# A change to a kernel

A Trainium2 kernel in raw Bass. Each change is traced through the code before it is run; then its result is given, and at the end why.

## The inputs

From the reference program:

~~~python
kernel_name = 'mk_cond_resid_d2_seqx_r4_56b5e0'
_drawn_inputs = setup_inputs
def setup_inputs(seed: int=0):
    np.random.seed(seed)
    _w = jnp.asarray
    def _rec_inputs():
        import jax
        import jax.numpy as jnp
        _rk = jax.random.key(seed)
        x = -0.000125 + 0.9999 * jax.random.normal(jax.random.fold_in(_rk, 1), (128, 64, 512), jnp.float32)
        _lenS = 64 - jax.random.randint(jax.random.fold_in(_rk, 7), (128,), 0, max(1, 64 // 4) + 1, jnp.int32)
        _lenS2 = 64 - jax.random.randint(jax.random.fold_in(_rk, 8), (128,), 0, max(1, 64 // 4) + 1, jnp.int32)
        cond_2048 = 0.000782532 + 0.100527 * jax.random.normal(jax.random.fold_in(_rk, 11), (128, 512), jnp.float32)
        return (x, cond_2048)
    x, cond_2048 = _rec_inputs()
    def _L0_cond_setup():
        import jax, jax.numpy as jnp
        import numpy as np
        key = jax.random.key(seed)
        k1, k2, k3 = jax.random.split(key, 3)
        B, L, D, K = (4, 1024, 512, 4)
        x = jax.random.normal(k1, (B, L, D), dtype=jnp.float32)
        w = jax.random.normal(k2, (K, 1, D), dtype=jnp.float32) * 0.1
        b = jax.random.normal(k3, (D,), dtype=jnp.float32) * 0.1
        return {'x': x, 'w': w, 'b': b}
    _L0_cond_all = _L0_cond_setup()
    _L0_cond_in = {k: v for k, v in _L0_cond_all.items() if k in ('b',)}
    del _L0_cond_all
    def _L1_cond_setup():
        import jax, jax.numpy as jnp
        import numpy as np
        B, T, D = (16, 128, 512)
        key = jax.random.key(seed)
        k0, k1, k2, k3 = jax.random.split(key, 4)
        scale = 1.0 / np.sqrt(D)
        return {'initial_state': jax.random.normal(k0, (B, D), jnp.float32), 'inputs': jax.random.normal(k1, (B, T, D), jnp.float32), 'W_ih': jax.random.normal(k2, (D, 3 * D), jnp.float32) * scale, 'W_hh': jax.random.normal(k3, (D, 3 * D), jnp.float32) * scale, 'b_ih': jnp.zeros((3 * D,), jnp.float32), 'b_hh': jnp.zeros((3 * D,), jnp.float32)}
    _L1_cond_all = _L1_cond_setup()
    _L1_cond_in = {k: v for k, v in _L1_cond_all.items() if k in ('W_ih', 'W_hh', 'b_ih', 'b_hh')}
    del _L1_cond_all
    return {'x': x, 'cond_2048': cond_2048, 'L0_cond_b': _L0_cond_in['b'], 'L1_cond_W_ih': _L1_cond_in['W_ih'], 'L1_cond_W_hh': _L1_cond_in['W_hh'], 'L1_cond_b_ih': _L1_cond_in['b_ih'], 'L1_cond_b_hh': _L1_cond_in['b_hh']}
def setup_inputs(seed=0):
    import zlib
    import numpy as np
    out = dict(_drawn_inputs(seed))
    spreads = {'L1_cond_b_ih': (0.0, 0.1), 'L1_cond_b_hh': (0.0, 0.272)}
    factors = {}
    for name, (base, spread) in spreads.items():
        noise = np.random.default_rng([zlib.crc32(name.encode()), seed]).standard_normal(out[name].shape)
        drawn = base * np.exp(spread * noise) if base else spread * noise
        out[name] = jnp.asarray(drawn.astype(out[name].dtype))
    for name, factor in factors.items():
        out[name] = (out[name] * factor).astype(out[name].dtype)
    return out
~~~

## The kernel

This version passes the check below.

~~~python
from contextlib import ExitStack
import concourse.bass as bass
from concourse import mybir
P = 128
F32 = mybir.dt.float32
F32R = mybir.dt.float32r
ALU = mybir.AluOpType
ACT = mybir.ActivationFunctionType
KW = 4
RING = 4
SLICE = 32
PIECE = 8
BANK = 512
def conv_residual_gru(
    nc: bass.Bass,
    x: bass.AP,
    taps: bass.AP,
    conv_b: bass.AP,
    w_ih: bass.AP,
    w_hh: bass.AP,
    b_ih: bass.AP,
    b_hh: bass.AP,
    out: bass.AP,
):
    B, T, D = x.shape
    K = taps.shape[0]
    NG = w_ih.shape[1]
    assert B == P and 2 * T == P and NG == 3 * D and D == BANK and K >= T and taps.shape[1] == D
    KB = D // P
    CH = D // (2 * P)
    GROUPS = P // SLICE
    PIECES = SLICE // PIECE
    NPIECE = CH * GROUPS * PIECES
    BPAIRS = BANK // P
    NBANK = CH * P // BPAIRS
    PBANKS = PIECE // BPAIRS
    STRIPS = P // SLICE
    def x_strip(k, q):
        c, g = k // 2, k % 2 * 2 + q // 2
        return c * 2 * P + q % 2 * P + g * SLICE
    R, Z, N = 0, D, 2 * D
    tap_rows = nc.dram_tensor("tap_rows", [2 * T, D], F32, kind="Internal").ap()
    xres = nc.dram_tensor("xres", [CH * GROUPS, B, T, 2 * SLICE], F32, kind="Internal").ap()
    BASE = 2048
    top = [BASE]
    def place(name, cols, dtype=F32, parts=P):
        t = nc.alloc_sbuf_tensor_at(name, [parts, cols], dtype, offset=top[0])
        top[0] += cols * KW
        return t
    x_at = top[0]
    x_sb = [place(f"x_sb{c}", B * P) for c in range(CH)]
    toep_at = top[0]
    toep = [place(f"toep{c}", T * P) for c in range(CH)]
    diag = [place(f"diag{n}", PIECE * P) for n in range(2)]
    stage_at = top[0]
    stage = place("stage", T * 2 * SLICE)
    conv_bias = place("conv_bias", D)
    ident = place("ident", P)
    assert top[0] <= nc.SBUF_PARTITION_SIZE_BYTES - 64
    top[0] = stage_at
    lag0 = place("lag0", D, parts=1)
    zeros = place("zeros", D, parts=T)
    hi, lo, raw = [], [], []
    for c, name in enumerate(("ih", "hh")):
        top[0] = x_at + c * B * P * KW
        hi.append(place(f"w_{name}_hi", KB * NG, F32R))
        lo.append(place(f"w_{name}_lo", KB * NG, F32R))
        raw.append([place(f"w_{name}_raw{n}", NG) for n in range(2)])
        assert top[0] <= x_at + (c + 1) * B * P * KW
    top[0] = toep_at
    h = place("h", D)
    xt = [place(f"xt{n}", D) for n in range(RING)]
    out_t = [place(f"out_t{n}", D) for n in range(RING)]
    hT_hi, hT_lo, xT_hi, xT_lo = (place(n, D, F32R) for n in ("hT_hi", "hT_lo", "xT_hi", "xT_lo"))
    pre_r, pre_z, r, z, n_gate = (place(n, D) for n in ("pre_r", "pre_z", "r", "z", "n_gate"))
    new_h, new_x, reset_h, pre_n = (place(n, D) for n in ("new_h", "new_x", "reset_h", "pre_n"))
    h_less_n, z_part = place("h_less_n", D), place("z_part", D)
    bias_ih, bias_hh, bias_rz = place("bias_ih", NG), place("bias_hh", NG), place("bias_rz", 2 * D)
    assert top[0] <= toep_at + CH * T * P * KW
    ctx = ExitStack()
    with ctx:
        bank = [ctx.enter_context(nc.psum_tensor(f"bank{n}", [P, BANK], F32)) for n in range(8)]
        ps_r, ps_z, ps_in, ps_hn, ps_xT, ps_hT = bank[:6]
        def sem(name):
            return ctx.enter_context(nc.semaphore(name))
        lag0_loaded = sem("lag0_loaded")
        lag0_plus_one = sem("lag0_plus_one")
        zeros_set = sem("zeros_set")
        tap_rows_stored = sem("tap_rows_stored")
        x_loaded = [sem(f"x_loaded{c}") for c in range(CH)]
        toep_loaded = [sem(f"toep_loaded{c}") for c in range(CH)]
        bias_loaded = sem("bias_loaded")
        diag_zeroed = sem("diag_zeroed")
        ident_set = sem("ident_set")
        diag_ready = sem("diag_ready")
        conv_done = sem("conv_done")
        stage_ready = sem("stage_ready")
        xres_stored = sem("xres_stored")
        raw_loaded = [[sem(f"raw_loaded{c}{n}") for n in range(2)] for c in range(2)]
        w_hi_ready = sem("w_hi_ready")
        w_lo_ready = sem("w_lo_ready")
        h0_loaded = sem("h0_loaded")
        gate_bias_loaded = sem("gate_bias_loaded")
        bias_rz_ready = sem("bias_rz_ready")
        xt_loaded = [sem(f"xt_loaded{n}") for n in range(RING)]
        xT_done = sem("xT_done")
        xT_hi_ready = sem("xT_hi_ready")
        xT_lo_ready = sem("xT_lo_ready")
        hT_done = sem("hT_done")
        hT_hi_ready = sem("hT_hi_ready")
        hT_lo_ready = sem("hT_lo_ready")
        gi_done = sem("gi_done")
        gh_r_done = sem("gh_r_done")
        gh_n_done = sem("gh_n_done")
        gh_z_done = sem("gh_z_done")
        new_x_ready = sem("new_x_ready")
        pre_r_ready = sem("pre_r_ready")
        r_ready = sem("r_ready")
        new_h_ready = sem("new_h_ready")
        reset_h_ready = sem("reset_h_ready")
        pre_n_ready = sem("pre_n_ready")
        n_ready = sem("n_ready")
        h_less_n_ready = sem("h_less_n_ready")
        pre_z_ready = sem("pre_z_ready")
        z_ready = sem("z_ready")
        z_part_ready = sem("z_part_ready")
        h_ready = sem("h_ready")
        out_ready = sem("out_ready")
        out_stored = [sem(f"out_stored{n}") for n in range(RING)]
        ROUNDS = T // RING
        assert T % RING == 0 and ROUNDS >= 3
        def rounds(eng, first, body):
            if first:
                for u in range(RING):
                    body(0, u)
            with eng.Fori(1 if first else 0, ROUNDS - 1) as i:
                for u in range(RING):
                    body(i, u)
            for u in range(RING):
                body(ROUNDS - 1, u)
        def last(i, u):
            return not isinstance(i, bass.RuntimeValue) and i == ROUNDS - 1 and u == RING - 1
        block = ctx.enter_context(nc.Block())
        @block.sync
        def _(sp):
            for c in range(CH):
                for half in range(2):
                    ch = (2 * c + half) * P
                    sp.dma_start(
                        x_sb[c][half * T:(half + 1) * T, :].rearrange("s (b i) -> s b i", b=B),
                        x[:, :, ch:ch + P].rearrange("b s i -> s b i"),
                    ).then_inc(x_loaded[c], 16)
            for g in range(CH * GROUPS):
                sp.wait_ge(stage_ready, (g + 1) * NBANK // (CH * GROUPS))
                sp.dma_start(xres[g].rearrange("b u e -> b (u e)"), stage[:, :]).then_inc(xres_stored, 16)
            sp.wait_ge(xres_stored, 16 * CH * GROUPS)
            for t in range(RING):
                sp.dma_start(
                    xt[t][:, :].rearrange("b (g e) -> b g e", g=CH * GROUPS),
                    xres[:, :, T - 1 - t, :].rearrange("g b e -> b g e"),
                ).then_inc(xt_loaded[t], 16)
            def step(i, u):
                sp.wait_ge(out_ready, i * RING + u + 1)
                t = i * RING + u
                sp.dma_start(out[:, bass.ds(t, 1), :].rearrange("b o d -> b (o d)"),
                             out_t[u][:, :]).then_inc(out_stored[u], 16)
                if isinstance(i, bass.RuntimeValue) or i < ROUNDS - 1:
                    back = T - 1 - RING - u - i * RING
                    sp.dma_start(
                        xt[u][:, :].rearrange("b (g o e) -> b g o e", g=CH * GROUPS, o=1),
                        xres[:, :, bass.ds(back, 1), :].rearrange("g b o e -> b g o e"),
                    ).then_inc(xt_loaded[u], 16)
            rounds(sp, False, step)
            for u in range(RING):
                sp.wait_ge(out_stored[u], 16 * ROUNDS)
        @block.gpsimd
        def _(pool):
            nc.gpsimd.memset(zeros[:, :], 0.0).then_inc(zeros_set, 1)
            for n in range(2):
                nc.gpsimd.memset(diag[n][:, :], 0.0).then_inc(diag_zeroed, 1)
            nc.gpsimd.memset(ident[:, :], 0.0).then_inc(ident_set, 1)
            pool.wait_ge(ident_set, 1)
            nc.gpsimd.affine_select(out=ident[:, :], in_=ident[:, :], compare_op=ALU.not_equal, fill=1.0,
                                    base=0, pattern=[[-1, P]], channel_multiplier=1).then_inc(ident_set, 1)
        @block.scalar
        def _(act):
            act.dma_start(lag0[:, :], taps[K - 1:K, :]).then_inc(lag0_loaded, 16)
            act.dma_start(conv_bias[:, :], conv_b.partition_broadcast(P)).then_inc(bias_loaded, 16)
            act.dma_start(tap_rows[0:T - 1, :], taps[K - T:K - 1, :]).then_inc(tap_rows_stored, 16)
            act.wait_ge(zeros_set, 1)
            act.dma_start(tap_rows[T:2 * T, :], zeros[:, :]).then_inc(tap_rows_stored, 16)
            act.wait_ge(lag0_plus_one, 1)
            act.dma_start(tap_rows[T - 1:T, :], lag0[:, :]).then_inc(tap_rows_stored, 16)
            act.wait_ge(tap_rows_stored, 48)
            for c in range(CH):
                for half in range(2):
                    ch = (2 * c + half) * P
                    src = tap_rows[0:T, ch:ch + P]
                    src = bass.AP(src.tensor, src.offset, [[D, T], [D, T], [1, P]])
                    act.dma_start(toep[c][half * T:(half + 1) * T, :].rearrange("s (u i) -> s u i", u=T),
                                  src).then_inc(toep_loaded[c], 16)
            def load_weights(c, w, k):
                for q in range(STRIPS):
                    row = x_strip(k, q) if c == 0 else k * P + q * SLICE
                    act.dma_start(raw[c][k % 2][q * SLICE:(q + 1) * SLICE, :],
                                  w[row:row + SLICE, :]).then_inc(raw_loaded[c][k % 2], 16)
            def split_hi(c, w, k):
                act.wait_ge(raw_loaded[c][k % 2], 16 * STRIPS * (k // 2 + 1))
                for q in range(NG // BANK):
                    m = nc.scalar.activation(hi[c][:, k * NG + q * BANK:k * NG + (q + 1) * BANK],
                                             raw[c][k % 2][:, q * BANK:(q + 1) * BANK], ACT.Copy)
                m.then_inc(w_hi_ready, 1)
                if k + 2 < KB:
                    act.wait_ge(w_lo_ready, c * KB + k + 1)
                    load_weights(c, w, k + 2)
            act.wait_ge(diag_zeroed, 2)
            for p in range(NPIECE):
                c, i0 = p // (NPIECE // CH), p % (NPIECE // CH) * PIECE
                if p % (NPIECE // CH) == 0:
                    act.wait_ge(toep_loaded[c], 32)
                if p >= 2:
                    act.wait_ge(conv_done, (p - 1) * PBANKS)
                for half in range(2):
                    rows = slice(half * T, (half + 1) * T)
                    m = nc.scalar.activation(
                        diag[p % 2][rows, :].rearrange("s (i h u) -> s i h u", i=PIECE, h=2)[:, :, half, :],
                        toep[c][rows, :].rearrange("s (u i) -> s i u", u=T)[:, i0:i0 + PIECE, :], ACT.Copy)
                m.then_inc(diag_ready, 1)
                if p == NPIECE // 2 + 2:
                    for k in range(2):
                        load_weights(0, w_ih, k)
                if p >= NPIECE - KB:
                    split_hi(0, w_ih, p - (NPIECE - KB))
            act.wait_ge(conv_done, NBANK)
            for k in range(2):
                load_weights(1, w_hh, k)
            act.dma_start(h[:, :], taps).then_inc(h0_loaded, 16)
            act.dma_start(bias_ih[:, :], b_ih.partition_broadcast(P)).then_inc(gate_bias_loaded, 16)
            act.dma_start(bias_hh[:, :], b_hh.partition_broadcast(P)).then_inc(gate_bias_loaded, 16)
            for k in range(KB):
                split_hi(1, w_hh, k)
            act.wait_ge(hT_done, 1)
            nc.scalar.activation(hT_hi[:, :], ps_hT[:, :], ACT.Copy).then_inc(hT_hi_ready, 1)
            act.wait_ge(xT_done, 1)
            nc.scalar.activation(xT_hi[:, :], ps_xT[:, :], ACT.Copy).then_inc(xT_hi_ready, 1)
            def step(i, u):
                t = i * RING + u
                act.wait_ge(pre_r_ready, t + 1)
                nc.scalar.activation(r[:, :], pre_r[:, :], ACT.Sigmoid).then_inc(r_ready, 1)
                if not last(i, u):
                    act.wait_ge(xT_done, t + 2)
                    nc.scalar.activation(xT_hi[:, :], ps_xT[:, :], ACT.Copy).then_inc(xT_hi_ready, 1)
                act.wait_ge(pre_n_ready, t + 1)
                nc.scalar.activation(n_gate[:, :], pre_n[:, :], ACT.Tanh).then_inc(n_ready, 1)
                act.wait_ge(pre_z_ready, t + 1)
                nc.scalar.activation(z[:, :], pre_z[:, :], ACT.Sigmoid).then_inc(z_ready, 1)
                if not last(i, u):
                    act.wait_ge(hT_done, t + 2)
                    nc.scalar.activation(hT_hi[:, :], ps_hT[:, :], ACT.Copy).then_inc(hT_hi_ready, 1)
            rounds(act, False, step)
        @block.vector
        def _(dve):
            dve.wait_ge(lag0_loaded, 16)
            nc.vector.tensor_scalar_add(lag0[:, :], lag0[:, :], 1.0).then_inc(lag0_plus_one, 1)
            dve.wait_ge(bias_loaded, 16)
            def split_lo(c, k):
                dve.wait_ge(w_hi_ready, c * KB + k + 1)
                for q in range(NG // BANK):
                    cols = slice(k * NG + q * BANK, k * NG + (q + 1) * BANK)
                    m = nc.vector.tensor_tensor(lo[c][:, cols], raw[c][k % 2][:, q * BANK:(q + 1) * BANK],
                                                hi[c][:, cols].bitcast(F32), ALU.subtract)
                m.then_inc(w_lo_ready, 1)
            for m in range(NBANK):
                g, i0 = m // (NBANK // (CH * GROUPS)), m % (NBANK // (CH * GROUPS)) * BPAIRS
                c = g // GROUPS
                dve.wait_ge(conv_done, m + 1)
                if i0 == 0:
                    if g == 0:
                        dve.wait_ge(tap_rows_stored, 48)
                    else:
                        dve.wait_ge(xres_stored, 16 * g)
                ch = c * 2 * P + (g % GROUPS) * SLICE + i0
                bias = conv_bias[:, c * 2 * P:(c + 1) * 2 * P].rearrange("b (h i) -> b i h", h=2)
                i1 = (g % GROUPS) * SLICE + i0
                nc.vector.tensor_tensor(
                    stage[:, :].rearrange("b (u h i) -> b i h u", h=2, i=SLICE)[:, i0:i0 + BPAIRS],
                    bank[m % 8][:, :].rearrange("b (i h u) -> b i h u", i=BPAIRS, h=2),
                    bias[:, i1:i1 + BPAIRS, :].unsqueeze(3).to_broadcast([P, BPAIRS, 2, T]),
                    ALU.add,
                ).then_inc(stage_ready, 1)
                p, end = m // PBANKS, m % PBANKS == PBANKS - 1
                if p >= NPIECE - KB and end:
                    split_lo(0, p - (NPIECE - KB))
            for k in range(KB):
                split_lo(1, k)
            dve.wait_ge(gate_bias_loaded, 32)
            nc.vector.tensor_tensor(bias_rz[:, :], bias_ih[:, 0:N], bias_hh[:, 0:N],
                                    ALU.add).then_inc(bias_rz_ready, 1)
            dve.wait_ge(bias_rz_ready, 1)
            def low_part(lo_out, psum, hi_in, hi_ready, lo_ready, count):
                dve.wait_ge(hi_ready, count)
                nc.vector.tensor_tensor(lo_out[:, :], psum[:, :], hi_in[:, :].bitcast(F32),
                                        ALU.subtract).then_inc(lo_ready, 1)
            low_part(hT_lo, ps_hT, hT_hi, hT_hi_ready, hT_lo_ready, 1)
            low_part(xT_lo, ps_xT, xT_hi, xT_hi_ready, xT_lo_ready, 1)
            def step(i, u):
                t = i * RING + u
                dve.wait_ge(gi_done, t + 1)
                nc.vector.tensor_tensor(new_x[:, :], ps_in[:, :], bias_ih[:, N:NG], ALU.add).then_inc(new_x_ready, 1)
                dve.wait_ge(gh_r_done, t + 1)
                nc.vector.tensor_tensor(pre_r[:, :], ps_r[:, :], bias_rz[:, R:R + D], ALU.add).then_inc(pre_r_ready, 1)
                if not last(i, u):
                    low_part(xT_lo, ps_xT, xT_hi, xT_hi_ready, xT_lo_ready, t + 2)
                dve.wait_ge(gh_n_done, t + 1)
                nc.vector.tensor_tensor(new_h[:, :], ps_hn[:, :], bias_hh[:, N:NG], ALU.add).then_inc(new_h_ready, 1)
                dve.wait_ge(new_h_ready, t + 1)
                dve.wait_ge(r_ready, t + 1)
                nc.vector.tensor_tensor(reset_h[:, :], new_h[:, :], r[:, :], ALU.mult).then_inc(reset_h_ready, 1)
                dve.wait_ge(reset_h_ready, t + 1)
                nc.vector.tensor_tensor(pre_n[:, :], reset_h[:, :], new_x[:, :], ALU.add).then_inc(pre_n_ready, 1)
                dve.wait_ge(n_ready, t + 1)
                nc.vector.tensor_tensor(h_less_n[:, :], h[:, :], n_gate[:, :],
                                        ALU.subtract).then_inc(h_less_n_ready, 1)
                dve.wait_ge(gh_z_done, t + 1)
                nc.vector.tensor_tensor(pre_z[:, :], ps_z[:, :], bias_rz[:, Z:Z + D], ALU.add).then_inc(pre_z_ready, 1)
                dve.wait_ge(h_less_n_ready, t + 1)
                dve.wait_ge(z_ready, t + 1)
                nc.vector.tensor_tensor(z_part[:, :], z[:, :], h_less_n[:, :], ALU.mult).then_inc(z_part_ready, 1)
                dve.wait_ge(z_part_ready, t + 1)
                nc.vector.tensor_tensor(h[:, :], n_gate[:, :], z_part[:, :], ALU.add).then_inc(h_ready, 1)
                dve.wait_ge(h_ready, t + 1)
                if isinstance(i, bass.RuntimeValue) or i > 0:
                    dve.wait_ge(out_stored[u], 16 * i)
                for c in range(CH):
                    m = nc.vector.tensor_tensor(
                        out_t[u][:, c * 2 * P:(c + 1) * 2 * P].rearrange("b (h g i) -> b h g i", h=2, g=GROUPS),
                        xt[u][:, c * 2 * P:(c + 1) * 2 * P].rearrange("b (g h i) -> b h g i", h=2, g=GROUPS),
                        h[:, c * 2 * P:(c + 1) * 2 * P].rearrange("b (h g i) -> b h g i", h=2, g=GROUPS),
                        ALU.add)
                m.then_inc(out_ready, 1)
                if not last(i, u):
                    low_part(hT_lo, ps_hT, hT_hi, hT_hi_ready, hT_lo_ready, t + 2)
            dve.wait_ge(h0_loaded, 16)
            rounds(dve, True, step)
        @block.tensor
        def _(pe):
            for p in range(NPIECE):
                c, i0 = p // (NPIECE // CH), p % (NPIECE // CH) * PIECE
                if i0 == 0:
                    pe.wait_ge(x_loaded[c], 32)
                pe.wait_ge(diag_ready, p + 1)
                for j in range(PIECE):
                    m = (p * PIECE + j) // BPAIRS
                    if j % BPAIRS == 0 and m >= 8:
                        pe.wait_ge(stage_ready, m - 7)
                    mm = nc.tensor.matmul(
                        bank[m % 8][:, j % BPAIRS * P:(j % BPAIRS + 1) * P],
                        x_sb[c][:, :].rearrange("s (b i) -> s i b", b=B)[:, i0 + j, :],
                        diag[p % 2][:, j * P:(j + 1) * P], start=True, stop=True)
                    if j % BPAIRS == BPAIRS - 1:
                        mm.then_inc(conv_done, 1)
            def transpose(psum, done, block_of):
                for k in range(KB):
                    mm = nc.tensor.transpose(psum[:, k * P:(k + 1) * P], block_of(k), ident[:, :])
                mm.then_inc(done, 1)
            def h_block(k):
                return h[:, k * P:(k + 1) * P]
            def x_block(u):
                return lambda k: xt[u][:, k * P:(k + 1) * P]
            def product(psum, part_hi, part_lo, which, gate, start, stop):
                for k in range(KB):
                    rows = slice(k * P, (k + 1) * P)
                    cols = slice(k * NG + gate, k * NG + gate + D)
                    for n, (a, w) in enumerate(((part_hi, hi), (part_hi, lo), (part_lo, hi))):
                        mm = nc.tensor.matmul(psum[:, :], a[:, rows], w[which][:, cols],
                                              start=start and k == 0 and n == 0,
                                              stop=stop and k == KB - 1 and n == 2)
                return mm
            def x_product(psum, gate, stop):
                return product(psum, xT_hi, xT_lo, 0, gate, True, stop)
            def h_product(psum, gate, start):
                return product(psum, hT_hi, hT_lo, 1, gate, start, True)
            pe.wait_ge(ident_set, 2)
            pe.wait_ge(h0_loaded, 16)
            pe.wait_ge(stage_ready, NBANK)
            transpose(ps_hT, hT_done, h_block)
            pe.wait_ge(xt_loaded[0], 16)
            transpose(ps_xT, xT_done, x_block(0))
            pe.wait_ge(w_lo_ready, KB)
            pe.wait_ge(xT_lo_ready, 1)
            x_product(ps_r, R, False)
            x_product(ps_in, N, True)
            x_product(ps_z, Z, False).then_inc(gi_done, 1)
            pe.wait_ge(w_lo_ready, 2 * KB)
            def step(i, u):
                t = i * RING + u
                pe.wait_ge(hT_lo_ready, t + 1)
                h_product(ps_r, R, False).then_inc(gh_r_done, 1)
                if not last(i, u):
                    nxt = (u + 1) % RING
                    pe.wait_ge(xt_loaded[nxt], 16 * (i + (u + 1) // RING) + 16)
                    transpose(ps_xT, xT_done, x_block(nxt))
                h_product(ps_hn, N, True).then_inc(gh_n_done, 1)
                h_product(ps_z, Z, False).then_inc(gh_z_done, 1)
                if not last(i, u):
                    pe.wait_ge(xT_lo_ready, t + 2)
                    pe.wait_ge(pre_r_ready, t + 1)
                    x_product(ps_r, R, False)
                    pe.wait_ge(new_x_ready, t + 1)
                    x_product(ps_in, N, True)
                    pe.wait_ge(h_ready, t + 1)
                    transpose(ps_hT, hT_done, h_block)
                    pe.wait_ge(pre_z_ready, t + 1)
                    x_product(ps_z, Z, False).then_inc(gi_done, 1)
            rounds(pe, False, step)
_INS = ["x", "cond_2048", "L0_cond_b", "L1_cond_W_ih", "L1_cond_W_hh", "L1_cond_b_ih", "L1_cond_b_hh"]
_OUTS = [((128, 64, 512), "float32")]
def kernel(**inputs):
    import numpy as _np
    import concourse.bacc as _bacc
    from concourse import mybir as _mybir
    from concourse.bass_utils import run_bass_kernel_spmd as _run
    nc = _bacc.Bacc("TRN2", target_bir_lowering=False, num_devices=1, dynamic_dma_scratch_size=1024)
    arrays, args = {}, []
    for name in _INS:
        a = _np.ascontiguousarray(inputs[name])
        arrays[f"in_{name}_dram"] = a
        args.append(nc.dram_tensor(f"in_{name}_dram", a.shape, _mybir.dt.from_np(a.dtype), kind="ExternalInput").ap())
    for i, (shape, dtype) in enumerate(_OUTS):
        dt = _mybir.dt.from_np(_np.dtype(dtype))
        args.append(nc.dram_tensor(f"out_{i}_dram", shape, dt, kind="ExternalOutput").ap())
    conv_residual_gru(nc, *args)
    r = _run(nc, [arrays], core_ids=[0])
    return r.results[0]["out_0_dram"]
~~~

## The check

Each version is built for the chip and then run in the instruction-level simulator with its race detector on. The run must end, and the outputs must be finite and agree with the reference within bounds. A version can fail by a data race, a semaphore race, a deadlock, NaN or inf, wrong values, a read of memory that it has not written, or a refusal by the build. The simulator fills memory that was never written with NaN and refuses most reads of bytes that still belong to an earlier tile. The race detector takes semaphore waits and drains, with what follows from them, as order. Queue order serves between TensorE's matmuls and transposes, except in the row-tile case below; on another engine it does not order a compute instruction's write after an earlier compute instruction's read, whatever the distance. It also counts as data races, when nothing orders them, two engines on one PSUM bank and 32-partition quadrant, reads included; two matmuls from different row tiles of one tiling mode into one bank and quadrant; and two Pool instructions in which different Q7 cores both read or both write the same 16 partitions, the cores being counted from each operand's start partition. A wait on an engine's compute instruction covers its earlier compute instructions. Most reads of SBUF or PSUM bytes last written under another tensor's name are refused, padding included.

## Change 1, to the kernel above

~~~diff
--- before.py
+++ after.py
@@ -25,7 +25,7 @@
     B, T, D = x.shape
     K = taps.shape[0]
     NG = w_ih.shape[1]
-    assert B == P and 2 * T == P and NG == 3 * D and D == BANK and K >= T and taps.shape[1] == D
+    assert B == P and 2 * T == P and NG == 3 * D and D == 4 * P == BANK and K >= T and taps.shape[1] == D
     KB = D // P
     CH = D // (2 * P)
     GROUPS = P // SLICE
@@ -39,44 +39,66 @@
         c, g = k // 2, k % 2 * 2 + q // 2
         return c * 2 * P + q % 2 * P + g * SLICE
     R, Z, N = 0, D, 2 * D
+    CHUNK_BANKS, GROUP_BANKS = NBANK // CH, NBANK // (CH * GROUPS)
+    HALF_U = T // 2
+    GCOLS = T * 2 * SLICE
     tap_rows = nc.dram_tensor("tap_rows", [2 * T, D], F32, kind="Internal").ap()
-    xres = nc.dram_tensor("xres", [CH * GROUPS, B, T, 2 * SLICE], F32, kind="Internal").ap()
-    BASE = 2048
-    top = [BASE]
+    xres = nc.dram_tensor("xres", [GROUPS, B, T, 2 * SLICE], F32, kind="Internal").ap()
+    top = [2048]
     def place(name, cols, dtype=F32, parts=P):
         t = nc.alloc_sbuf_tensor_at(name, [parts, cols], dtype, offset=top[0])
         top[0] += cols * KW
         return t
-    x_at = top[0]
+    x0_at = top[0]
     x_sb = [place(f"x_sb{c}", B * P) for c in range(CH)]
-    toep_at = top[0]
-    toep = [place(f"toep{c}", T * P) for c in range(CH)]
+    x1_at = x0_at + B * P * KW
+    toep1_at = top[0]
+    toep1 = place("toep1", T * P)
+    diag_at = top[0]
     diag = [place(f"diag{n}", PIECE * P) for n in range(2)]
-    stage_at = top[0]
-    stage = place("stage", T * 2 * SLICE)
     conv_bias = place("conv_bias", D)
     ident = place("ident", P)
+    h = place("h", D)
+    toep0_at = top[0]
+    toep0 = place("toep0", T * P)
+    toep = [toep0, toep1]
+    stage_at = top[0]
+    stage_odd = place("stage_odd", GCOLS)
     assert top[0] <= nc.SBUF_PARTITION_SIZE_BYTES - 64
+    top[0] = toep1_at + HALF_U * P * KW
+    stage_even = place("stage_even", GCOLS)
+    assert top[0] <= diag_at
+    top[0] = x0_at
+    kept = place("kept", GROUPS * GCOLS)
+    assert top[0] <= x1_at
     top[0] = stage_at
     lag0 = place("lag0", D, parts=1)
     zeros = place("zeros", D, parts=T)
-    hi, lo, raw = [], [], []
-    for c, name in enumerate(("ih", "hh")):
-        top[0] = x_at + c * B * P * KW
+    top[0] = toep0_at
+    raw = [place(f"w_{name}_raw", KB * NG) for name in ("ih", "hh")]
+    assert top[0] <= stage_at + GCOLS * KW
+    top[0] = x1_at
+    hi, lo = [], []
+    for name in ("ih", "hh"):
         hi.append(place(f"w_{name}_hi", KB * NG, F32R))
         lo.append(place(f"w_{name}_lo", KB * NG, F32R))
-        raw.append([place(f"w_{name}_raw{n}", NG) for n in range(2)])
-        assert top[0] <= x_at + (c + 1) * B * P * KW
-    top[0] = toep_at
-    h = place("h", D)
-    xt = [place(f"xt{n}", D) for n in range(RING)]
+    assert top[0] <= diag_at
+    top[0] = diag_at
+    hT_hi, hT_lo, xT_hi, xT_lo = (place(n, D, F32R) for n in ("hT_hi", "hT_lo", "xT_hi", "xT_lo"))
+    xt = [place("xt0", D)]
+    assert top[0] <= diag_at + (2 * PIECE * P + D) * KW
+    top[0] = toep0_at
+    xt += [place(f"xt{n}", D) for n in range(1, RING)]
     out_t = [place(f"out_t{n}", D) for n in range(RING)]
-    hT_hi, hT_lo, xT_hi, xT_lo = (place(n, D, F32R) for n in ("hT_hi", "hT_lo", "xT_hi", "xT_lo"))
     pre_r, pre_z, r, z, n_gate = (place(n, D) for n in ("pre_r", "pre_z", "r", "z", "n_gate"))
     new_h, new_x, reset_h, pre_n = (place(n, D) for n in ("new_h", "new_x", "reset_h", "pre_n"))
-    h_less_n, z_part = place("h_less_n", D), place("z_part", D)
-    bias_ih, bias_hh, bias_rz = place("bias_ih", NG), place("bias_hh", NG), place("bias_rz", 2 * D)
-    assert top[0] <= toep_at + CH * T * P * KW
+    h_less_n = place("h_less_n", D)
+    bias_ih, bias_hh = place("bias_ih", NG), place("bias_hh", NG)
+    assert top[0] <= stage_at + GCOLS * KW
+    def stage(g):
+        if g >= GROUPS:
+            return kept[:, (g - GROUPS) * GCOLS:(g - GROUPS + 1) * GCOLS]
+        return (stage_odd if g % 2 else stage_even)[:, :]
     ctx = ExitStack()
     with ctx:
         bank = [ctx.enter_context(nc.psum_tensor(f"bank{n}", [P, BANK], F32)) for n in range(8)]
@@ -95,8 +117,9 @@
         diag_ready = sem("diag_ready")
         conv_done = sem("conv_done")
         stage_ready = sem("stage_ready")
-        xres_stored = sem("xres_stored")
-        raw_loaded = [[sem(f"raw_loaded{c}{n}") for n in range(2)] for c in range(2)]
+        xres_stored = [sem(f"xres_stored{n}") for n in ("_even", "_odd")]
+        toep_zeroed = [sem(f"toep_zeroed{n}") for n in range(2)]
+        raw_loaded = [sem(f"raw_loaded_{name}") for name in ("ih", "hh")]
         w_hi_ready = sem("w_hi_ready")
         w_lo_ready = sem("w_lo_ready")
         h0_loaded = sem("h0_loaded")
@@ -140,36 +163,75 @@
                 body(ROUNDS - 1, u)
         def last(i, u):
             return not isinstance(i, bass.RuntimeValue) and i == ROUNDS - 1 and u == RING - 1
+        def thirds(k):
+            return [slice(c, c + D) for c in range(k * NG, (k + 1) * NG, D)]
         block = ctx.enter_context(nc.Block())
+        def load_toeplitz(eng, c, part):
+            for half in range(2):
+                ch = (2 * c + half) * P
+                rows = T - part * HALF_U
+                src = tap_rows[part * HALF_U:, ch:ch + P]
+                src = bass.AP(src.tensor, src.offset, [[D, rows], [D, HALF_U], [1, P]])
+                cols = slice(part * HALF_U * P, (part + 1) * HALF_U * P)
+                eng.dma_start(toep[c][half * T:half * T + rows, cols].rearrange("s (u i) -> s u i", i=P),
+                              src).then_inc(toep_loaded[c], 16)
+        def zero_toeplitz(eng, c, half):
+            eng.memset(toep[c][half * T + HALF_U:(half + 1) * T, HALF_U * P:T * P], 0.0).then_inc(toep_zeroed[half], 1)
         @block.sync
         def _(sp):
-            for c in range(CH):
+            def load_x(c, b0, b1):
                 for half in range(2):
                     ch = (2 * c + half) * P
                     sp.dma_start(
-                        x_sb[c][half * T:(half + 1) * T, :].rearrange("s (b i) -> s b i", b=B),
-                        x[:, :, ch:ch + P].rearrange("b s i -> s b i"),
+                        x_sb[c][half * T:(half + 1) * T, b0 * P:b1 * P].rearrange("s (b i) -> s b i", i=P),
+                        x[b0:b1, :, ch:ch + P].rearrange("b s i -> s b i"),
                     ).then_inc(x_loaded[c], 16)
-            for g in range(CH * GROUPS):
-                sp.wait_ge(stage_ready, (g + 1) * NBANK // (CH * GROUPS))
-                sp.dma_start(xres[g].rearrange("b u e -> b (u e)"), stage[:, :]).then_inc(xres_stored, 16)
-            sp.wait_ge(xres_stored, 16 * CH * GROUPS)
-            for t in range(RING):
+            def store_group(g):
+                sp.wait_ge(stage_ready, (g + 1) * GROUP_BANKS)
+                sp.dma_start(xres[g].rearrange("b u e -> b (u e)"), stage(g)).then_inc(xres_stored[g % 2], 16)
+            load_x(0, 0, B)
+            sp.wait_ge(toep_loaded[0], 64)
+            load_x(1, 0, B // 2)
+            store_group(0)
+            load_x(1, B // 2, B)
+            store_group(1)
+            load_toeplitz(sp, 1, 0)
+            store_group(2)
+            sp.wait_ge(xres_stored[0], 32)
+            load_toeplitz(sp, 1, 1)
+            store_group(3)
+            sp.wait_ge(diag_ready, NPIECE // CH)
+            sp.wait_ge(xres_stored[1], 32)
+            for which, w in enumerate((w_ih, w_hh)):
+                for k in range(KB):
+                    for q in range(STRIPS):
+                        row = k * P + q * SLICE if which else x_strip(k, q)
+                        sp.dma_start(raw[which][q * SLICE:(q + 1) * SLICE, k * NG:(k + 1) * NG],
+                                     w[row:row + SLICE, :]).then_inc(raw_loaded[which], 16)
+            def load_xt(u, back):
                 sp.dma_start(
-                    xt[t][:, :].rearrange("b (g e) -> b g e", g=CH * GROUPS),
-                    xres[:, :, T - 1 - t, :].rearrange("g b e -> b g e"),
-                ).then_inc(xt_loaded[t], 16)
+                    xt[u][:, 0:D // 2].rearrange("b (g o e) -> b g o e", g=GROUPS, o=1),
+                    xres[:, :, bass.ds(back, 1), :].rearrange("g b o e -> b g o e"),
+                ).then_inc(xt_loaded[u], 16)
+                sp.dma_start(
+                    xt[u][:, D // 2:D].rearrange("b (g e) -> b g e", g=GROUPS),
+                    kept[:, :].rearrange("b (g u e) -> b g (u e)", g=GROUPS, u=T)[
+                        :, :, bass.ds(back * (2 * SLICE), 2 * SLICE)],
+                ).then_inc(xt_loaded[u], 16)
+            sp.wait_ge(stage_ready, NBANK)
+            load_xt(0, T - 1)
+            sp.wait_ge(w_lo_ready, 2 * KB)
+            for b, bias in ((b_ih, bias_ih), (b_hh, bias_hh)):
+                sp.dma_start(bias[:, :], b.partition_broadcast(P)).then_inc(gate_bias_loaded, 16)
+            for t in range(1, RING):
+                load_xt(t, T - 1 - t)
             def step(i, u):
                 sp.wait_ge(out_ready, i * RING + u + 1)
                 t = i * RING + u
                 sp.dma_start(out[:, bass.ds(t, 1), :].rearrange("b o d -> b (o d)"),
                              out_t[u][:, :]).then_inc(out_stored[u], 16)
                 if isinstance(i, bass.RuntimeValue) or i < ROUNDS - 1:
-                    back = T - 1 - RING - u - i * RING
-                    sp.dma_start(
-                        xt[u][:, :].rearrange("b (g o e) -> b g o e", g=CH * GROUPS, o=1),
-                        xres[:, :, bass.ds(back, 1), :].rearrange("g b o e -> b g o e"),
-                    ).then_inc(xt_loaded[u], 16)
+                    load_xt(u, T - 1 - RING - u - i * RING)
             rounds(sp, False, step)
             for u in range(RING):
                 sp.wait_ge(out_stored[u], 16 * ROUNDS)
@@ -182,42 +244,31 @@
             pool.wait_ge(ident_set, 1)
             nc.gpsimd.affine_select(out=ident[:, :], in_=ident[:, :], compare_op=ALU.not_equal, fill=1.0,
                                     base=0, pattern=[[-1, P]], channel_multiplier=1).then_inc(ident_set, 1)
+            pool.wait_ge(ident_set, 2)
+            zero_toeplitz(nc.gpsimd, 0, 0)
+            pool.wait_ge(toep_zeroed[0], 1)
+            pool.wait_ge(xres_stored[0], 32)
+            zero_toeplitz(nc.gpsimd, 1, 0)
         @block.scalar
         def _(act):
             act.dma_start(lag0[:, :], taps[K - 1:K, :]).then_inc(lag0_loaded, 16)
             act.dma_start(conv_bias[:, :], conv_b.partition_broadcast(P)).then_inc(bias_loaded, 16)
             act.dma_start(tap_rows[0:T - 1, :], taps[K - T:K - 1, :]).then_inc(tap_rows_stored, 16)
+            act.dma_start(h[:, :], taps).then_inc(h0_loaded, 16)
             act.wait_ge(zeros_set, 1)
             act.dma_start(tap_rows[T:2 * T, :], zeros[:, :]).then_inc(tap_rows_stored, 16)
             act.wait_ge(lag0_plus_one, 1)
             act.dma_start(tap_rows[T - 1:T, :], lag0[:, :]).then_inc(tap_rows_stored, 16)
             act.wait_ge(tap_rows_stored, 48)
-            for c in range(CH):
-                for half in range(2):
-                    ch = (2 * c + half) * P
-                    src = tap_rows[0:T, ch:ch + P]
-                    src = bass.AP(src.tensor, src.offset, [[D, T], [D, T], [1, P]])
-                    act.dma_start(toep[c][half * T:(half + 1) * T, :].rearrange("s (u i) -> s u i", u=T),
-                                  src).then_inc(toep_loaded[c], 16)
-            def load_weights(c, w, k):
-                for q in range(STRIPS):
-                    row = x_strip(k, q) if c == 0 else k * P + q * SLICE
-                    act.dma_start(raw[c][k % 2][q * SLICE:(q + 1) * SLICE, :],
-                                  w[row:row + SLICE, :]).then_inc(raw_loaded[c][k % 2], 16)
-            def split_hi(c, w, k):
-                act.wait_ge(raw_loaded[c][k % 2], 16 * STRIPS * (k // 2 + 1))
-                for q in range(NG // BANK):
-                    m = nc.scalar.activation(hi[c][:, k * NG + q * BANK:k * NG + (q + 1) * BANK],
-                                             raw[c][k % 2][:, q * BANK:(q + 1) * BANK], ACT.Copy)
-                m.then_inc(w_hi_ready, 1)
-                if k + 2 < KB:
-                    act.wait_ge(w_lo_ready, c * KB + k + 1)
-                    load_weights(c, w, k + 2)
+            for part in range(2):
+                load_toeplitz(act, 0, part)
             act.wait_ge(diag_zeroed, 2)
             for p in range(NPIECE):
                 c, i0 = p // (NPIECE // CH), p % (NPIECE // CH) * PIECE
-                if p % (NPIECE // CH) == 0:
-                    act.wait_ge(toep_loaded[c], 32)
+                if i0 == 0:
+                    act.wait_ge(toep_loaded[c], 64)
+                    for half in range(2):
+                        act.wait_ge(toep_zeroed[half], c + 1)
                 if p >= 2:
                     act.wait_ge(conv_done, (p - 1) * PBANKS)
                 for half in range(2):
@@ -226,23 +277,18 @@
                         diag[p % 2][rows, :].rearrange("s (i h u) -> s i h u", i=PIECE, h=2)[:, :, half, :],
                         toep[c][rows, :].rearrange("s (u i) -> s i u", u=T)[:, i0:i0 + PIECE, :], ACT.Copy)
                 m.then_inc(diag_ready, 1)
-                if p == NPIECE // 2 + 2:
-                    for k in range(2):
-                        load_weights(0, w_ih, k)
-                if p >= NPIECE - KB:
-                    split_hi(0, w_ih, p - (NPIECE - KB))
             act.wait_ge(conv_done, NBANK)
-            for k in range(2):
-                load_weights(1, w_hh, k)
-            act.dma_start(h[:, :], taps).then_inc(h0_loaded, 16)
-            act.dma_start(bias_ih[:, :], b_ih.partition_broadcast(P)).then_inc(gate_bias_loaded, 16)
-            act.dma_start(bias_hh[:, :], b_hh.partition_broadcast(P)).then_inc(gate_bias_loaded, 16)
-            for k in range(KB):
-                split_hi(1, w_hh, k)
-            act.wait_ge(hT_done, 1)
-            nc.scalar.activation(hT_hi[:, :], ps_hT[:, :], ACT.Copy).then_inc(hT_hi_ready, 1)
-            act.wait_ge(xT_done, 1)
-            nc.scalar.activation(xT_hi[:, :], ps_xT[:, :], ACT.Copy).then_inc(xT_hi_ready, 1)
+            for which in range(2):
+                act.wait_ge(raw_loaded[which], 16 * KB * STRIPS)
+                for k in range(KB):
+                    for cols in thirds(k):
+                        m = nc.scalar.activation(hi[which][:, cols], raw[which][:, cols], ACT.Copy)
+                        m.then_inc(w_hi_ready, 1)
+                if which == 0:
+                    act.wait_ge(hT_done, 1)
+                    nc.scalar.activation(hT_hi[:, :], ps_hT[:, :], ACT.Copy).then_inc(hT_hi_ready, 1)
+                    act.wait_ge(xT_done, 1)
+                    nc.scalar.activation(xT_hi[:, :], ps_xT[:, :], ACT.Copy).then_inc(xT_hi_ready, 1)
             def step(i, u):
                 t = i * RING + u
                 act.wait_ge(pre_r_ready, t + 1)
@@ -263,52 +309,50 @@
             dve.wait_ge(lag0_loaded, 16)
             nc.vector.tensor_scalar_add(lag0[:, :], lag0[:, :], 1.0).then_inc(lag0_plus_one, 1)
             dve.wait_ge(bias_loaded, 16)
-            def split_lo(c, k):
-                dve.wait_ge(w_hi_ready, c * KB + k + 1)
-                for q in range(NG // BANK):
-                    cols = slice(k * NG + q * BANK, k * NG + (q + 1) * BANK)
-                    m = nc.vector.tensor_tensor(lo[c][:, cols], raw[c][k % 2][:, q * BANK:(q + 1) * BANK],
-                                                hi[c][:, cols].bitcast(F32), ALU.subtract)
-                m.then_inc(w_lo_ready, 1)
+            zero_toeplitz(nc.vector, 0, 1)
+            def low_part(lo_out, psum, hi_in, hi_ready, lo_ready, count):
+                dve.wait_ge(hi_ready, count)
+                nc.vector.tensor_tensor(lo_out[:, :], psum[:, :], hi_in[:, :].bitcast(F32),
+                                        ALU.subtract).then_inc(lo_ready, 1)
             for m in range(NBANK):
-                g, i0 = m // (NBANK // (CH * GROUPS)), m % (NBANK // (CH * GROUPS)) * BPAIRS
+                g, i0 = m // GROUP_BANKS, m % GROUP_BANKS * BPAIRS
                 c = g // GROUPS
+                if m == CHUNK_BANKS:
+                    dve.wait_ge(xres_stored[0], 32)
+                    zero_toeplitz(nc.vector, 1, 1)
                 dve.wait_ge(conv_done, m + 1)
-                if i0 == 0:
-                    if g == 0:
-                        dve.wait_ge(tap_rows_stored, 48)
-                    else:
-                        dve.wait_ge(xres_stored, 16 * g)
-                ch = c * 2 * P + (g % GROUPS) * SLICE + i0
+                if i0 == 0 and g == 1:
+                    dve.wait_ge(tap_rows_stored, 48)
+                elif i0 == 0 and g in (2, 3):
+                    dve.wait_ge(xres_stored[g % 2], 16)
+                i1 = (g % GROUPS) * SLICE + i0
                 bias = conv_bias[:, c * 2 * P:(c + 1) * 2 * P].rearrange("b (h i) -> b i h", h=2)
-                i1 = (g % GROUPS) * SLICE + i0
                 nc.vector.tensor_tensor(
-                    stage[:, :].rearrange("b (u h i) -> b i h u", h=2, i=SLICE)[:, i0:i0 + BPAIRS],
+                    stage(g).rearrange("b (u h i) -> b i h u", h=2, i=SLICE)[:, i0:i0 + BPAIRS],
                     bank[m % 8][:, :].rearrange("b (i h u) -> b i h u", i=BPAIRS, h=2),
                     bias[:, i1:i1 + BPAIRS, :].unsqueeze(3).to_broadcast([P, BPAIRS, 2, T]),
                     ALU.add,
                 ).then_inc(stage_ready, 1)
-                p, end = m // PBANKS, m % PBANKS == PBANKS - 1
-                if p >= NPIECE - KB and end:
-                    split_lo(0, p - (NPIECE - KB))
-            for k in range(KB):
-                split_lo(1, k)
+            for which in range(2):
+                for k in range(KB):
+                    for n, cols in enumerate(thirds(k)):
+                        dve.wait_ge(w_hi_ready, (which * KB + k) * 3 + n + 1)
+                        m = nc.vector.tensor_tensor(lo[which][:, cols], raw[which][:, cols],
+                                                    hi[which][:, cols].bitcast(F32), ALU.subtract)
+                    m.then_inc(w_lo_ready, 1)
+                if which == 0:
+                    low_part(hT_lo, ps_hT, hT_hi, hT_hi_ready, hT_lo_ready, 1)
+                    low_part(xT_lo, ps_xT, xT_hi, xT_hi_ready, xT_lo_ready, 1)
             dve.wait_ge(gate_bias_loaded, 32)
-            nc.vector.tensor_tensor(bias_rz[:, :], bias_ih[:, 0:N], bias_hh[:, 0:N],
+            nc.vector.tensor_tensor(bias_ih[:, 0:N], bias_ih[:, 0:N], bias_hh[:, 0:N],
                                     ALU.add).then_inc(bias_rz_ready, 1)
             dve.wait_ge(bias_rz_ready, 1)
-            def low_part(lo_out, psum, hi_in, hi_ready, lo_ready, count):
-                dve.wait_ge(hi_ready, count)
-                nc.vector.tensor_tensor(lo_out[:, :], psum[:, :], hi_in[:, :].bitcast(F32),
-                                        ALU.subtract).then_inc(lo_ready, 1)
-            low_part(hT_lo, ps_hT, hT_hi, hT_hi_ready, hT_lo_ready, 1)
-            low_part(xT_lo, ps_xT, xT_hi, xT_hi_ready, xT_lo_ready, 1)
             def step(i, u):
                 t = i * RING + u
                 dve.wait_ge(gi_done, t + 1)
                 nc.vector.tensor_tensor(new_x[:, :], ps_in[:, :], bias_ih[:, N:NG], ALU.add).then_inc(new_x_ready, 1)
                 dve.wait_ge(gh_r_done, t + 1)
-                nc.vector.tensor_tensor(pre_r[:, :], ps_r[:, :], bias_rz[:, R:R + D], ALU.add).then_inc(pre_r_ready, 1)
+                nc.vector.tensor_tensor(pre_r[:, :], ps_r[:, :], bias_ih[:, R:R + D], ALU.add).then_inc(pre_r_ready, 1)
                 if not last(i, u):
                     low_part(xT_lo, ps_xT, xT_hi, xT_hi_ready, xT_lo_ready, t + 2)
                 dve.wait_ge(gh_n_done, t + 1)
@@ -322,12 +366,12 @@
                 nc.vector.tensor_tensor(h_less_n[:, :], h[:, :], n_gate[:, :],
                                         ALU.subtract).then_inc(h_less_n_ready, 1)
                 dve.wait_ge(gh_z_done, t + 1)
-                nc.vector.tensor_tensor(pre_z[:, :], ps_z[:, :], bias_rz[:, Z:Z + D], ALU.add).then_inc(pre_z_ready, 1)
+                nc.vector.tensor_tensor(pre_z[:, :], ps_z[:, :], bias_ih[:, Z:Z + D], ALU.add).then_inc(pre_z_ready, 1)
                 dve.wait_ge(h_less_n_ready, t + 1)
                 dve.wait_ge(z_ready, t + 1)
-                nc.vector.tensor_tensor(z_part[:, :], z[:, :], h_less_n[:, :], ALU.mult).then_inc(z_part_ready, 1)
+                nc.vector.tensor_tensor(h_less_n[:, :], z[:, :], h_less_n[:, :], ALU.mult).then_inc(z_part_ready, 1)
                 dve.wait_ge(z_part_ready, t + 1)
-                nc.vector.tensor_tensor(h[:, :], n_gate[:, :], z_part[:, :], ALU.add).then_inc(h_ready, 1)
+                nc.vector.tensor_tensor(h[:, :], n_gate[:, :], h_less_n[:, :], ALU.add).then_inc(h_ready, 1)
                 dve.wait_ge(h_ready, t + 1)
                 if isinstance(i, bass.RuntimeValue) or i > 0:
                     dve.wait_ge(out_stored[u], 16 * i)
@@ -347,7 +391,7 @@
             for p in range(NPIECE):
                 c, i0 = p // (NPIECE // CH), p % (NPIECE // CH) * PIECE
                 if i0 == 0:
-                    pe.wait_ge(x_loaded[c], 32)
+                    pe.wait_ge(x_loaded[c], 64 if c else 32)
                 pe.wait_ge(diag_ready, p + 1)
                 for j in range(PIECE):
                     m = (p * PIECE + j) // BPAIRS
@@ -384,7 +428,7 @@
             pe.wait_ge(h0_loaded, 16)
             pe.wait_ge(stage_ready, NBANK)
             transpose(ps_hT, hT_done, h_block)
-            pe.wait_ge(xt_loaded[0], 16)
+            pe.wait_ge(xt_loaded[0], 32)
             transpose(ps_xT, xT_done, x_block(0))
             pe.wait_ge(w_lo_ready, KB)
             pe.wait_ge(xT_lo_ready, 1)
@@ -398,7 +442,7 @@
                 h_product(ps_r, R, False).then_inc(gh_r_done, 1)
                 if not last(i, u):
                     nxt = (u + 1) % RING
-                    pe.wait_ge(xt_loaded[nxt], 16 * (i + (u + 1) // RING) + 16)
+                    pe.wait_ge(xt_loaded[nxt], 32 * (i + (u + 1) // RING) + 32)
                     transpose(ps_xT, xT_done, x_block(nxt))
                 h_product(ps_hn, N, True).then_inc(gh_n_done, 1)
                 h_product(ps_z, Z, False).then_inc(gh_z_done, 1)
~~~

### Trace

1. Hunks, in the diff's order.
- The assert gains `4 * P`.
- `xres` shrinks to 4 groups, and CHUNK_BANKS=32, GROUP_BANKS=8, HALF_U=32 and GCOLS=4096 appear.
- The SBUF map is rebuilt: `stage` becomes `stage_even`, `stage_odd` and `kept`; `raw` is whole; `bias_rz` and `z_part` go.
- Semaphores: `xres_stored` is split in two, `toep_zeroed` is new, `raw_loaded` has one per weight.
- New helpers: `thirds`, `load_toeplitz`, `zero_toeplitz`.
- SP takes the second-chunk Toeplitz load, the weights, the biases and a two-DMA `load_xt`.
- Pool and DVE zero a Toeplitz corner. ACT loads `h` early and splits by thirds.
- DVE gets new stage waits and in-place `bias_ih` and `h_less_n`. PE waits become 64 and 32-based.

2. Space in bytes. x_sb0 2048, x_sb1 67584, toep1 133120, diag 165888, conv_bias 174080, ident 176128, h 176640, toep0 178688, stage_odd 211456 to 227840. The Trainium skill (SBUF) gives 224 KiB active, 229376; less 64 is 229312, so 227840 fits. Overlays: stage_even 149504..165888 (the u>=32 columns of toep1); kept 2048..67584 (exactly x_sb0); raw 178688..227840 (toep0 plus stage_odd); hi/lo 67584..165888 (x_sb1 plus toep1); hT/xT parts over diag; xt0 over conv_bias; the rest 178688..225792 over raw. Each assert holds, some with equality.

3. Toeplitz values. Part 0: 64 rows, 32 u, element (s,u)=tap_rows[s+u], largest row 94 of 128. Part 1 starts at row 32 with 32 rows: tap_rows[32+s+u'], again s+u. The missing corner is s>=32, u>=32, so s+u>=64, which is zero in `tap_rows`. `zero_toeplitz` covers partitions 32..63 and 96..127, columns 4096..8191. Every byte of toep is written under its own name. Four DMAs give 64, matching `toep_loaded[c], 64`.

4. Do the Pool memsets clash between Q7 cores? A start at partition 32 puts core 0 where core 2 wrote for `ident`. `pool.wait_ge(ident_set, 2)` follows the affine_select and covers the earlier memsets, and `toep_zeroed[0], 1` separates the two corner memsets. Ordered.

5. Is `tap_rows` ready for SP's loads? SP passes `toep_loaded[0], 64`, whose DMAs ACT issued after `tap_rows_stored, 48`. Ordered by that chain.

6. Stage reuse. g=0 writes fresh bytes. g=1 writes stage_odd over lag0 and zeros, after `tap_rows_stored, 48`. g=2 waits `xres_stored[0]` 16 and g=3 waits `xres_stored[1]` 16. Can store 2 feed g=2's wait? It needs stage_ready 24, which DVE reaches only after that wait, so no. At m=32 DVE waits `xres_stored[0], 32`, covering stores 0 and 2, before clearing toep1's corner; Pool waits the same value, and SP too before part 1. Part 0 touches 133120..149504 only, beside stage_even.

7. Could chunk 1 deadlock? ACT at p=16 needs toep_zeroed 2, which needs stores 0 and 2, which need stage_ready 24, which comes from p<=11. SP's part 1 follows store 2. SP stops for stage_ready 8 and 16 between the x_sb1 halves, both from chunk 0; PE's `64 if c else 32` matches four DMAs and two. No cycle.

8. `kept` over x_sb0: DVE's first write, m=32, follows `conv_done` 33. That PE wait covers all chunk-0 matmuls, so their reads of x_sb0 are finished. Groups 4..7 use separate 4096-column blocks, so no reuse wait is needed.

9. Weights. SP waits `diag_ready` 16, so ACT's toep0 reads for p=0..15 are complete, and `xres_stored[1]` 32, so stage_odd has been read. Sixteen strips per weight make 256 = 16*4*4. Row order keeps `x_strip` for w_ih only.

10. hi/lo over x_sb1 and toep1: ACT waits `conv_done` 64, which follows diag_ready 32 through PE, so ACT's own earlier toep1 reads are ordered before its writes too. `w_hi_ready` steps per third: which=0,k=0,n=0 waits 1; which=1,k=0 waits 13; the last waits 24. `w_lo_ready` counts 4 and then 8, as PE expects.

11. hT_hi over diag: after conv_done 64, so PE's reads are finished. hT_lo and xT_lo on DVE follow the hi semaphores. In ACT's interleave, hT_done needs ident, h0 and stage_ready 64; xT_done needs xt_loaded[0] 32, which SP issues after the raw loads and stage_ready 64. None of those wait on the second weight split, so it cannot lock. xt0 replaces conv_bias only after stage_ready 64, the last bias read.

12. Does DVE overwrite raw it read itself? Queue order would not serve. `new_x`, `pre_r` and the rest lie over raw; but SP waits `w_lo_ready` 8, then loads the biases, and DVE waits `gate_bias_loaded` 32 before any of these writes. ACT's raw reads precede w_hi_ready 24, which DVE has met; ACT's first write of `r` follows pre_r_ready. xt1..xt3 are issued after the same w_lo wait.

13. `load_xt`: two DMAs, 32 per load. PE's waits: t=0 awaits xt[1] 32; middle i=7,u=3 awaits xt[0] 32*8+32=288, its ninth load; the final wait, i=15,u=2, xt[3] 512, its sixteenth. Reloads follow out_ready, past the PE and DVE reads. Source columns: back*64 within each 4096 block, matching `(u h i)`; back runs 63 down to 0 (i=14,u=3: 59-3-56=0). Halves 0:256 and 256:512 give the old eight-group order. xres is complete, since SP waited both semaphores at 32. The register-offset SBUF source moves only within the free dimension, with partitions in dim 0, as the skill (DMA) requires. `kept` is not overwritten later, since hi begins at 67584.

14. In-place operands. `bias_ih[:, 0:N]` is rewritten and bias_rz_ready awaited before use, while columns N:NG stay raw for new_x. `h_less_n` is multiplied after h_less_n_ready, read after z_part_ready, and its next write follows the awaited h_ready. The values match the former separate buffers. `h` now sits alone at 176640, so its early load touches nothing; PE and DVE still wait h0_loaded.

15. PSUM: the banks are unchanged; the gate products begin after stage_ready 64, so conv bank reads are over. No deleted name (`bias_rz`, `z_part`, `x_at`, `split_lo`) remains in use in the changed hunks.

16. Weighing: no fault stands. The riskiest new access is the many-tenant region 178688..227840, closed by `sp.wait_ge(w_lo_ready, 2 * KB)` together with `dve.wait_ge(gate_bias_loaded, 32)`. A smaller doubt is the builder's treatment of `back * (2 * SLICE)` as a runtime SBUF offset. The forecast is a pass.

Verdict before the run: it passes the check (chance of passing: 84 in 100).

### Result

The version passed the check.

## Why change 1 passed

A near version failed with a data race:

~~~text
RaceCondition: Serialization hazard (Pool instruction with Q7 core 2 writing SBUF partitions 32-47 then Pool instruction with Q7 core 0 writing SBUF partitions 32-47): the earlier instruction is Pool instruction #7 and engine Pool is only synchronized with Pool instructions through #4 when the current instruction issues; two Q7 cores both reading, or both writing, the same 16 SBUF partitions at the same time can corrupt data and hang the Pool engine (seen on trn2 hardware). Make the Pool engine wait for the earlier instruction's completion before it issues the current one.
Earlier instruction:
[cut]
~~~

From that version to this one:

~~~diff
--- before.py
+++ after.py
@@ -119,5 +119,5 @@
         stage_ready = sem("stage_ready")
         xres_stored = [sem(f"xres_stored{n}") for n in ("_even", "_odd")]
-        toep_zeroed = sem("toep_zeroed")
+        toep_zeroed = [sem(f"toep_zeroed{n}") for n in range(2)]
         raw_loaded = [sem(f"raw_loaded_{name}") for name in ("ih", "hh")]
         w_hi_ready = sem("w_hi_ready")
@@ -177,5 +177,5 @@
                               src).then_inc(toep_loaded[c], 16)
         def zero_toeplitz(eng, c, half):
-            eng.memset(toep[c][half * T + HALF_U:(half + 1) * T, HALF_U * P:T * P], 0.0).then_inc(toep_zeroed, 1)
+            eng.memset(toep[c][half * T + HALF_U:(half + 1) * T, HALF_U * P:T * P], 0.0).then_inc(toep_zeroed[half], 1)
         @block.sync
         def _(sp):
@@ -241,9 +241,11 @@
             for n in range(2):
                 nc.gpsimd.memset(diag[n][:, :], 0.0).then_inc(diag_zeroed, 1)
-            zero_toeplitz(nc.gpsimd, 0, 0)
             nc.gpsimd.memset(ident[:, :], 0.0).then_inc(ident_set, 1)
             pool.wait_ge(ident_set, 1)
             nc.gpsimd.affine_select(out=ident[:, :], in_=ident[:, :], compare_op=ALU.not_equal, fill=1.0,
                                     base=0, pattern=[[-1, P]], channel_multiplier=1).then_inc(ident_set, 1)
+            pool.wait_ge(ident_set, 2)
+            zero_toeplitz(nc.gpsimd, 0, 0)
+            pool.wait_ge(toep_zeroed[0], 1)
             pool.wait_ge(xres_stored[0], 32)
             zero_toeplitz(nc.gpsimd, 1, 0)
@@ -266,5 +268,6 @@
                 if i0 == 0:
                     act.wait_ge(toep_loaded[c], 64)
-                    act.wait_ge(toep_zeroed, 2 * (c + 1))
+                    for half in range(2):
+                        act.wait_ge(toep_zeroed[half], c + 1)
                 if p >= 2:
                     act.wait_ge(conv_done, (p - 1) * PBANKS)
~~~

The easiest break was on Pool. `zero_toeplitz` clears `toep[c][half * T + HALF_U:(half + 1) * T, ...]`; for half 0 that operand starts at partition 32, so core 0 writes partitions 32-47. The neighbouring memsets of `diag` and `ident` start at partition 0, so there core 2 writes 32-47.

In the near version the corner memset sat directly after the `diag` memsets and directly before the `ident` memset, with no wait on either side. Its message fits the first side: core 2 writing 32-47, then core 0 writing 32-47, with Pool synchronized only through #4 while the earlier instruction is #7. The printed text does not name the buffers, but only a corner memset starts at partition 32, so a corner memset is the later instruction. A `diag` memset followed by chunk 0's corner memset is likely; chunk 1's corner memset after the affine_select, with `ident_set` awaited on Pool only to 1, pairs the same cores, and the passing version orders both.

The passing version moves the corner memset after `pool.wait_ge(ident_set, 2)`, which waits for the affine_select and covers the earlier memsets. `pool.wait_ge(toep_zeroed[0], 1)` then waits for the corner memset itself. Splitting `toep_zeroed` by half lets that wait mean Pool's own memset, since DVE increments only `toep_zeroed[1]`.

The deciding rule comes from the message and the check; the Trainium skill (GPSIMD) agrees that consecutive Pool instructions are no barrier between cores.

The trace in hindsight. The forecast was right, and step 4 decided it: it put core 0 where core 2 wrote and closed the risk on `ident_set` 2. One detail of step 7 is false: SP stops for stage_ready 8 between the x_sb1 halves, but for 16 only after `load_x(1, B // 2, B)`, the second half; both counts still come from chunk 0, so its finding of no cycle stands.

Recounted: stage_odd ends at 227840 against 229312; `w_hi_ready` 13 and 24; PE's waits 288 and 512; `back` 0 at i=14, u=3. "Only" in step 6 holds: g=2's wait cannot be fed by store 2.

Step 16's open doubt, the runtime offset `back * (2 * SLICE)`, is settled for the build and the simulator; on a chip it is not run.

To carry over. When a Pool instruction whose operand starts at a partition other than 0 is added beside Pool instructions that start at 0, count the Q7 cores from each start and look for a completion wait or an explicit drain between every two instructions in which different cores both read or both write the same 16 partitions.
